# A change to a kernel

A Trainium2 kernel in raw Bass. Each change is traced through the code before it is run; then its result is given, and at the end why.

## The inputs

From the reference program:

~~~python
kernel_name = 'mk_rec_standalone_d1_rec_r8_705aee'
_drawn_inputs = setup_inputs
def setup_inputs(seed: int=0):
    np.random.seed(seed)
    _w = jnp.asarray
    def _rec_inputs():
        import jax
        import jax.numpy as jnp
        _rk = jax.random.key(seed)
        r_input = jax.random.randint(jax.random.fold_in(_rk, 1), (512, 200), 23, 149997, jnp.int32)
        return r_input
    r_input = _rec_inputs()
    def _L0_rec_setup():
        import jax, jax.numpy as jnp
        import numpy as np
        NTOKEN = 18750
        NINP = 64
        NHID = 2 * NINP
        NEDGE = 300000
        B, L = (64, 200)
        def gcn_conv(x, W, b, src, dst, n):
            h = x @ W
            deg = jnp.zeros((n,), h.dtype).at[dst].add(1.0) + 1.0
            dinv = jax.lax.rsqrt(deg)
            norm = dinv[src] * dinv[dst]
            agg = jax.ops.segment_sum(h[src] * norm[:, None], dst, num_segments=n)
            return agg + h * (dinv * dinv)[:, None] + b
        key = jax.random.key(seed)
        ks = jax.random.split(key, 8)
        def xavier(k, shape):
            scale = (2.0 / (shape[0] + shape[1])) ** 0.5
            return scale * jax.random.normal(k, shape, jnp.float32)
        emb = xavier(ks[0], (NTOKEN, NINP)).at[0].set(0.0)
        W1 = xavier(ks[1], (NINP, NHID))
        b1 = jnp.zeros((NHID,), jnp.float32)
        W2 = xavier(ks[2], (NHID, NINP))
        b2 = jnp.zeros((NINP,), jnp.float32)
        edge_index = jax.random.randint(ks[3], (2, NEDGE), 0, NTOKEN, dtype=jnp.int32).astype(jnp.int64)
        inp = jax.random.randint(ks[4], (B, L), 0, NTOKEN, dtype=jnp.int32).astype(jnp.int64)
        input_timestamp = jax.random.randint(ks[5], (B, L), 0, 37500, dtype=jnp.int32).astype(jnp.int64)
        return {'emb': emb, 'W1': W1, 'b1': b1, 'W2': W2, 'b2': b2, 'input': inp, 'input_timestamp': input_timestamp, 'edge_index': edge_index}
    _L0_rec_all = _L0_rec_setup()
    _L0_rec_in = {k: v for k, v in _L0_rec_all.items() if k in ('emb', 'W1', 'b1', 'W2', 'b2', 'input_timestamp', 'edge_index')}
    del _L0_rec_all
    return {'r_input': r_input, 'L0_rec_emb': _L0_rec_in['emb'], 'L0_rec_W1': _L0_rec_in['W1'], 'L0_rec_b1': _L0_rec_in['b1'], 'L0_rec_W2': _L0_rec_in['W2'], 'L0_rec_b2': _L0_rec_in['b2'], 'L0_rec_input_timestamp': _L0_rec_in['input_timestamp'], 'L0_rec_edge_index': _L0_rec_in['edge_index']}
def setup_inputs(seed=0):
    import zlib
    import numpy as np
    out = dict(_drawn_inputs(seed))
    spreads = {'L0_rec_b1': (0.0, 0.1), 'L0_rec_b2': (0.0, 0.1)}
    factors = {'L0_rec_emb': 8.0, 'L0_rec_W1': 8.0}
    for name, (base, spread) in spreads.items():
        noise = np.random.default_rng([zlib.crc32(name.encode()), seed]).standard_normal(out[name].shape)
        drawn = base * np.exp(spread * noise) if base else spread * noise
        out[name] = jnp.asarray(drawn.astype(out[name].dtype))
    for name, factor in factors.items():
        out[name] = (out[name] * factor).astype(out[name].dtype)
    return out
~~~

## The kernel

This version passes the check below. Parts that the changes do not touch are left out, as marked.

~~~python
from contextlib import ExitStack
import concourse.bass as bass
from concourse import mybir
ALU = mybir.AluOpType
ACT = mybir.ActivationFunctionType
AX = mybir.AxisListType
F32 = mybir.dt.float32
BF16 = mybir.dt.bfloat16
I32 = mybir.dt.int32
I16 = mybir.dt.int16
P = 128
NODES, F, HID, EDGES = 18750, 64, 128, 300000
# ... lines 13 to 15 left out
LAST = NODES - 1
# ... lines 17 to 19 left out
RCOLS = -(-RT // ROUND) * ROUND
FILL = 25
BLOCKS = -(-NODES // P)
BB = 8
NBATCH = 19
PADB = BB * NBATCH
FULLB = NODES // P
TAIL = NODES - FULLB * P
PARTS = 3
ROW = PARTS * F
ARENA = 260 * ROW
CHUNKS, SB = 5, 16
COLS = (1 << SB) // P
ALL = CHUNKS * COLS
# ... lines 34 to 41 left out
HH = 8
TT = 4
HALVES = EC // HH
HU = 6
SUP, SPE, ST = 4, 24, 68
ZB0 = SPE * SUP
ZB = BLOCKS - ZB0
ZT, ZLAST = 18, 10
# ... lines 50 to 53 left out
TQ = -(-PT // P)
BT = 4
FBS = BLOCKS - SUP + 1
FBMAX = (FBS * FBS - 1) * ((1 << 15) + 1)
SBT = ST // BT
NB = SPE * SBT
NPAIR = NB // 2
# ... lines 61 to 63 left out
def gcn_program(nc, r_input, emb, w1, b1, w2, b2, edges, out):
# ... lines 65 to 71 stand in the diff
        def sb(name, shape, dt):
            return ctx.enter_context(nc.sbuf_tensor(name, shape, dt))
        def sem(name):
            return ctx.enter_context(nc.semaphore(name))
        arena = sb("arena", [P, ARENA], BF16)
        xtab = arena[:, 0:PADB * ROW]
        xtab4 = xtab.rearrange("p (b a f) -> p b a f", a=PARTS, f=F)
        acc = arena[:, PADB * ROW:PADB * ROW + 2 * PADB * F].bitcast(F32)
        acc3 = acc.rearrange("p (b f) -> p b f", f=F)
# ... lines 81 to 90 left out
        rel = temp[:, ALL + 2 * TQ * P:ALL + 2 * TQ * P + TQ * P // 2].bitcast(I16)
# ... lines 92 to 107 left out
        grow = steps_oh[:, :, 0:BT * ROW]
        dwin = oh[:, :, :].rearrange("p h e -> p (h e)")[:, 0:2 * BT * SUP * P].rearrange("p (s t e) -> p s t e", s=2, t=BT)
# ... lines 110 to 115 stand in the diff
        sidx = sb("sidx", [P, DT], I32)
        free = res[:, :, :].rearrange("p n f -> p (n f)")
# ... lines 118 to 127 left out
        ends_i = sb("ends_i", [P, TQ], I32)
        ends_h = sb("ends_h", [P, TQ], BF16)
        ends_f = sb("ends_f", [P, TQ], F32)
# ... lines 131 to 138 stand in the diff
        diff = sb("diff", [P, P], F32)
        stepsum = sb("stepsum", [P, PADB], F32)
        colf = sb("colf", [P, P], F32)
        rowf = sb("rowf", [P, 1], F32)
        ident = sb("ident", [P, P], F32)
# ... lines 144 to 149 stand in the diff
        w1t = sb("w1t", [HID, P], F32)
# ... lines 151 to 153 left out
        b2r = sb("b2r", [P, F], F32)
        w12 = sb("w12", [P, P], F32)
        c12 = sb("c12", [P, F], F32)
# ... lines 157 to 170 left out
        lrow = sb("lrow", [P, F], F32)
        fill = zring[:, :, :].rearrange("p u f -> p (u f)")[:, 0:2 * FILL * F].bitcast(F32)
# ... lines 173 to 179 left out
        psum = [ctx.enter_context(nc.psum_tensor(f"ps{i}", [P, 512], F32)) for i in range(8)]
        pg = psum[0:2]
        py = [psum[2:4], psum[4:6]]
        pz = psum[6:8]
        emb_in = sem("emb_in")
# ... lines 185 to 197 left out
        root = sem("root")
# ... lines 199 to 205 stand in the diff
        turned = sem("turned")
        ev_dve = sem("ev_dve")
        ev_act = sem("ev_act")
        key_out = sem("key_out")
        sources_ready = sem("sources_ready")
        rel_ready = sem("rel_ready")
        rel_out = sem("rel_out")
        ends_ready = sem("ends_ready")
        bc = sem("bc")
        sorted_ready = sem("sorted_ready")
        srow_in = [sem(f"srow_in{s}") for s in range(2)]
        s_ready = sem("s_ready")
        gmm = sem("gmm")
        evac = sem("evac")
        d_ready = sem("d_ready")
        ymm = sem("ymm")
        y_evac = sem("y_evac")
        gathered = [sem(f"gathered{u}") for u in range(ZT)]
        zmm = sem("zmm")
        z_evac = sem("z_evac")
# ... lines 226 to 233 left out
        x_mm = sem("x_mm")
# ... lines 235 to 252 stand in the diff
        out_idx = sem("out_idx")
# ... lines 254 to 256 left out
        block = ctx.enter_context(nc.Block())
# ... lines 258 to 264 stand in the diff
        for k in range(1, SB + 1):
# ... lines 266 to 300 left out
        final, spare = cur, other
        SORT_STEPS = done
# ... lines 303 to 306 left out
        EV = [(sum(t[2] for t, d in zip(turns[:n], BY_DVE) if d), sum(t[2] for t, d in zip(turns[:n], BY_DVE) if not d))
              for n in range(len(turns) + 1)]
# ... lines 309 to 314 stand in the diff
            return x.rearrange("p (b f) -> p b f", f=F)
# ... lines 316 to 324 left out
        def _(sp):
            for n, side in ((1, dst_raw), (0, src_raw)):
                sp.dma_start(side[:, 0:EFULL], edges[n][0:EFULL * P].rearrange("(p j) -> p j", p=P)).then_inc(edge_in, 16)
            sp.dma_start(w1s[:, :], w1).then_inc(w_in, 16)
            sp.dma_start(w2s[:, :], w2).then_inc(w_in, 16)
            sp.dma_start(b1s[:, :], b1.rearrange("(h a) -> h a", a=1)).then_inc(w_in, 16)
            sp.dma_start(b2r[:, :], b2.rearrange("(a f) -> a f", a=1).to_broadcast([P, F])).then_inc(w_in, 16)
            sp.dma_start(req[:, :], r_input.rearrange("a b -> (a b)").rearrange("(p t) -> p t", p=P)).then_inc(req_in, 16)
            sp.wait_ge(const, 1)
            for n, side in ((1, dst_raw), (0, src_raw)):
                sp.dma_start(side[0:EREST, EFULL:EFULL + 1],
# ... lines 336 to 368 stand in the diff
            sp.wait_ge(filled, 16)
        @block.gpsimd
        def _(pool):
# ... lines 372 to 377 left out
            for k in range(SB):
# ... lines 379 to 384 left out
                pool.iota(dst, pattern=[d for d in pattern if d[1] > 1], base=0, channel_multiplier=0,
# ... lines 386 to 411 stand in the diff
                    many = pool.value_load(flag[0:1, 0:1], min_val=0, max_val=1)
                with pool.If(many >= 1):
                    pool.wait_ge(x_begin, layer + 1)
                    pool.dma_start(k_a, saved).then_inc(x_keys, 16)
                    with pool.Fori(0, ALL) as t:
# ... lines 417 to 431 stand in the diff
                for q in range(QG):
# ... lines 433 to 438 left out
                for q in range(QG):
                    with pool.If(most > r * ROUND + q * OG):
                        pool.wait_ge(got[q], (r + 1) * (16 * OG))
                        pool.sem_inc(held, 1)
# ... lines 443 to 447 left out
                for q in range(QG):
                    with pool.If(most > r * ROUND + q * OG):
                        pool.wait_ge(put[q], (r + 1) * (16 * OG))
                        pool.sem_inc(held, 1)
                pool.sem_inc(round_done, 1)
        @block.scalar
        def _(act):
            act.wait_ge(nlo_ready, 1)
            act.activation(first_sign[:, :], nlo[:, 0:1], ACT.Sign)
            with act.Fori(0, HALVES // HU) as i:
                for s in range(HU // 3):
# ... lines 459 to 461 left out
                                                   bias=nlo[:, bass.ds(i * (HU * HH) + ((3 * s + 2) * HH + t), 1)])
# ... lines 463 to 482 stand in the diff
                    if what != "from_l":
                        for c in range(turns[n_turn][2]):
                            to = dst[:, c * COLS:(c + 1) * COLS]
                            if k == SB + 1 and c == 4:
                                to = k_e[:, :]
                            if k == SB + 3 and c:
                                to = turns[n_turn][1][:, c * COLS:(c + 1) * COLS]
# ... lines 490 to 514 stand in the diff
                act.wait_ge(picked, 1)
# ... lines 516 to 518 left out
        def _(pe):
            visits = Count(pe, "pe_visits")
            pe.sem_inc(hist_mm, HFREE)
            pe.sem_inc(ymm, FREE)
            pe.sem_inc(zmm, ZT)
            pe.wait_ge(const, 2)
            pe.wait_ge(w_in, 64)
            pe.transpose(psum[6][:, 0:F], w1s[:, :], ident[0:F, 0:F]).then_inc(setup_mm, 1)
# ... lines 527 to 529 left out
            def count_half(bank, h, n, steps=None):
                blk = oh[:, h, P * HH:(P + BLOCKS) * HH].rearrange("p (s j t) -> p s j t", s=HH // TT, t=TT)
# ... lines 532 to 537 left out
                mm.then_inc(hist_mm, 1)
            def count_end(bank):
                pe.matmul(bank[:, 0:BLOCKS], ones[:, :], zero[:, :], start=False, stop=True).then_inc(counted, 1)
# ... lines 541 to 555 left out
            pe.wait_ge(deg_steps, 1)
# ... lines 557 to 562 stand in the diff
                    pe.wait_ge(ev_dve, EV[n][0])
                if EV[n][1]:
                    pe.wait_ge(ev_act, EV[n][1])
                for c in range(units):
                    for q in range(COLS // P):
                        mm = pe.transpose(psum[c][:, q * P:(q + 1) * P],
                                          src[:, c * COLS + q * P:c * COLS + (q + 1) * P], ident[:, :])
                    mm.then_inc(turned, 1)
# ... lines 571 to 576 stand in the diff
                for q in range(4 * c, min(4 * c + 4, TQ)):
                    mm = pe.transpose(psum[c][:, (q - 4 * c) * P:(q - 4 * c + 1) * P], final[:, q * P:(q + 1) * P], ident[:, :])
                mm.then_inc(turned, 1)
            pe.wait_ge(ends_ready, 1)
            for c in range(4):
                for q in range(4 * c, min(4 * c + 4, TQ)):
                    mm = pe.matmul(psum[4 + c][:, (q - 4 * c) * P:(q - 4 * c + 1) * P], ends_h[:, q:q + 1].to_broadcast([P, P]),
                                   ident_h[:, :], start=True, stop=True)
                mm.then_inc(bc, 1)
            pe.wait_ge(ends_ready, 2)
            pe.matmul(psum[0][:, 0:1], ones[:, :], bad_h[:, :], start=True, stop=True).then_inc(bc, 1)
            pe.wait_ge(sorted_ready, 1)
# ... lines 589 to 595 stand in the diff
                        fbp[0:1, j:j + 2], engines=[pe.engine], min_val=0, max_val=FBMAX,
                        skip_runtime_bounds_check_because="every field holds a clamped block number")[1]
                def gather(j, t, k):
# ... lines 599 to 602 left out
                    mm = pe.matmul(pg[t // 2][:, t % 2 * ROW:(t % 2 + 1) * ROW], s_oh[:, j // 2 % 2, k, e:e + P],
                                   arena[:, bass.ds(fb * ROW + k * ROW, ROW)], start=(k == 0), stop=(k == SUP - 1))
                    if t % 2 and k == SUP - 1:
                        mm.then_inc(gmm, 1)
# ... lines 607 to 610 left out
                def z_tiles(j):
                    for n in z_range(j):
                        blk, u = n // ZT, n % ZT
# ... lines 614 to 631 left out
                for j in range(NB):
# ... lines 633 to 638 left out
                    for t in range(BT):
                        if t % 2 == 0:
                            pe.wait_ge(evac, 2 * layer * NB + 2 * j + t // 2 + 1 + FREE)
# ... lines 642 to 645 left out
                with pe.If(many >= 1):
                    with pe.Fori(0, ALL) as t:
                        pe.wait_ge(x_idx, t + (layer * ALL + 1))
                        pe.transpose(psum[7][0:1, 0:P], xdsf[:, 0:1], ident[:, :]).then_inc(x_tr, 1)
                        pe.wait_ge(x_ends, t + (layer * ALL + 1))
                        pe.sem_inc(held, 1)
                        s = pe.value_load(xspan[0:1, 0:1], min_val=0, max_val=PADB - 1)
                        pe.wait_ge(x_got[layer], t * 16 + 16)
                        pe.sem_inc(held, 1)
                        with pe.Fori(0, s + 1) as j:
                            visits.add()
                            pe.wait_ge(x_oh, visits.value())
                            for a in range(PARTS):
                                mm = pe.matmul(psum[6][:, 0:F], xoh, zring[:, 0, a * F:(a + 1) * F],
                                               start=(a == 0), stop=(a == PARTS - 1))
# ... lines 661 to 687 stand in the diff
            chain = Count(dve, "dve_chain")
            blk_reg = dve.alloc_register("dve_block")
            at = [0]
# ... lines 691 to 693 left out
            def link(ins):
                at[0] += 1
                ins.then_inc(step, 1)
                dve.wait_ge(step, at[0])
            def one_hots(lane_of, block_of, half, h, n):
                dve.wait_ge(hist_mm, n)
                both = ((oh[:, h, 0:P * HH], lane_of, P), (oh[:, h, P * HH:(P + BLOCKS) * HH], block_of, BLOCKS))
                for o, d, m in both[0 if lane_of is not None else 1:]:
                    dve.tensor_tensor(o.rearrange("p (s j t) -> p s j t", s=HH // TT, t=TT),
                                      iorep[:, 0:m, :].unsqueeze(1).to_broadcast([P, HH // TT, m, TT]),
                                      d[:, bass.ds(half * HH, HH)].rearrange("p (s t) -> p s t", t=TT).unsqueeze(2)
                                      .to_broadcast([P, HH // TT, m, TT]), ALU.is_equal).then_inc(hist_oh, 1)
            dve.sem_inc(s_ready, FREE)
# ... lines 707 to 813 left out
            link(dve.tensor_tensor(nwt[:, :], dinv[:, :], dinv[:, :], ALU.mult))
            link(dve.tensor_tensor(nwt[:, :], nwt[:, :], deg[:, :], ALU.mult))
            link(dve.tensor_scalar(nwt[:, :], nwt[:, :], -0.5, 1.5, ALU.mult, ALU.add))
# ... lines 817 to 824 stand in the diff
                if n == 0:
# ... lines 826 to 834 left out
                elif n == 2:
# ... lines 836 to 839 left out
                    dve.sem_inc(counts_in, 1)
# ... lines 841 to 928 left out
            dve.wait_ge(step, at[0])
# ... lines 930 to 935 left out
            dve.sem_inc(sorted_ready, 1)
            more = dve.value_load(nmore_i[0:1, 0:1], min_val=1, max_val=MORE)
            with dve.Fori(0, more) as r:
# ... lines 939 to 944 left out
                chain.add()
# ... lines 946 to 967 stand in the diff
                    for k in range(SUP):
                        made = dve.tensor_scalar(s_oh[:, p % 2, k, :], srow[:, p % 2, :], lanes[:, k:k + 1], None, ALU.is_equal)
                    made.then_inc(s_ready, 1)
                def y_out(sl):
# ... lines 972 to 975 left out
                    done.then_inc(y_evac, 1)
                def z_out(blk):
                    dve.tensor_reduce(acc[:, (ZB0 + blk) * F:(ZB0 + blk + 1) * F],
                                      pz[blk % 2][:, 0:ROW].rearrange("p (a f) -> p f a", f=F), AX.X, ALU.add).then_inc(z_evac, 1)
                def taken_out(j0, j1):
                    for sl in range(SPE):
                        if j0 <= (sl + 1) * SBT - 1 < j1:
                            y_out(sl)
# ... lines 984 to 989 stand in the diff
                    taken_out(j - 2, j - 1)
                    for n in z_range(j):
                        dve.tensor_scalar(zoh[:, n % ZT, :], io_h[:, 0:P], dl[:, PT + n:PT + n + 1], None, ALU.is_equal)
                    for t in range(BT):
# ... lines 994 to 999 stand in the diff
                        cb = comp[:, 0:RCOLS].bitcast(I32)
                        rtmp = keys[:, 0:2 * RCOLS]
                        t0, t1 = rtmp[:, 0:RCOLS], rtmp[:, RCOLS:2 * RCOLS]
# ... lines 1003 to 1005 left out
                        link(dve.tensor_scalar(t0, comp[:, 0:RCOLS], 0.0, float(1 << 20), ALU.is_equal, ALU.mult))
                        link(dve.tensor_tensor(ccol[:, 1, :], t0, t1, ALU.add))
# ... lines 1008 to 1015 stand in the diff
                        ins.then_inc(x_chain, 1)
                        dve.wait_ge(x_chain, chain.value())
                    made_x = [layer * 12 * CHUNKS]
                    def prepared(ins):
# ... lines 1020 to 1032 stand in the diff
                        prepared(dve.tensor_scalar(t3, t0, float(SUP * P), float(-SUP * P), ALU.mult, ALU.add))
                        prepared(dve.tensor_tensor(t0.bitcast(F32), t2, t3, ALU.add))
# ... lines 1035 to 1041 left out
                    dve.sem_inc(held, 1)
                    with dve.Fori(0, ALL) as t:
                        then(dve.tensor_copy(xsrc[:, :], k_a[:, bass.ds(t, 1)].bitcast(I32)))
                        then(dve.tensor_copy(xdsf[:, :], k_b[:, bass.ds(t, 1)]))
                        dve.sem_inc(x_idx, 1)
                        dve.wait_ge(x_tr, t + (layer * ALL + 1))
                        dve.sem_inc(held, 1)
# ... lines 1049 to 1053 left out
                        dve.sem_inc(x_ends, 1)
                        dve.sem_inc(held, 1)
                        first = dve.value_load(xends_i[0:1, 0:1], min_val=0, max_val=PADB - 1)
                        s = dve.value_load(xspan[0:1, 0:1], min_val=0, max_val=PADB - 1)
                        with dve.Fori(0, s + 1) as j:
# ... lines 1059 to 1063 left out
                            dve.wait_ge(x_mm, visits.value())
# ... lines 1065 to 1088 stand in the diff
    import concourse.bacc as bacc
# ... lines 1090 to 1100 left out
~~~

## The check

Each version is built for the chip and then run in the instruction-level simulator with its race detector on. The run must end, and the outputs must be finite and agree with the reference within bounds. A version can fail by a data race, a semaphore race, a deadlock, NaN or inf, wrong values, a read of memory that it has not written, or a refusal by the build. The simulator fills memory that was never written with NaN and refuses most reads of bytes that still belong to an earlier tile.

## Change 1, to the kernel above

~~~diff
--- before.py
+++ after.py
@@ -65,7 +65,7 @@
     table = nc.dram_tensor("table", (PADB * P, ROW), BF16, kind="Internal").ap()
     srel = nc.dram_tensor("srel", (1, TQ * P * P), I16, kind="Internal").ap()
     saved = nc.dram_tensor("saved", (P, ALL), F32, kind="Internal").ap()
-    last = nc.dram_tensor("last", (1, F), F32, kind="Internal").ap()
+    table1 = nc.dram_tensor("table1", (BLOCKS * P, ROW), BF16, kind="Internal").ap()
     nodes = nc.dram_tensor("nodes", (NODES, F), F32, kind="Internal").ap()
     ctx = ExitStack()
     with ctx:
@@ -110,6 +110,7 @@
         zring = sb("zring", [P, ZT, ROW], BF16)
         zoh = sb("zoh", [P, ZT, P], BF16)
         res = sb("res", [P, 2, BB * F], F32)
+        zt = res
         io_h = sb("io_h", [P, SUP * P], I16)
         lanes = sb("lanes", [P, SUP], F32)
         dl = sb("dl", [P, ALL], F32)
@@ -131,8 +132,7 @@
         fbp = sb("fbp", [1, TQ * P // BT], I32)
         fbq = sb("fbq", [1, TQ * P // BT], I32)
         half = sgn_l[:, :, :].rearrange("p n j -> p (n j)").bitcast(F32)
-        stage, zt = (half[:, n * 2 * BB * F:(n + 1) * 2 * BB * F].rearrange("p (n f) -> p n f", n=2) for n in range(2))
-        tnode = arena[:, PADB * ROW + 2 * PADB * F:PADB * ROW + 2 * PADB * F + 2 * BB * F].bitcast(F32)
+        xpart = half[:, 0:SUP * ROW].bitcast(BF16).rearrange("p (n k a f) -> p n k a f", n=2, k=SUP, a=PARTS)
         dinv = sb("dinv", [P, PADB], F32)
         deg = sb("deg", [P, PADB], F32)
         nwt = sb("nwt", [P, PADB], F32)
@@ -144,6 +144,7 @@
         ident_h = sb("ident_h", [P, P], BF16)
         ones = sb("ones", [P, P], BF16)
         onesf = sb("onesf", [P, P], F32)
+        minus_h = onesf[:, 0:P // 2].bitcast(BF16)
         zero = sb("zero", [P, BLOCKS], BF16)
         first_sign = sb("first_sign", [P, 1], F32)
         w1s = sb("w1s", [F, HID], F32)
@@ -199,7 +200,6 @@
         scaled = sem("scaled")
         hi_done = sem("hi_done")
         mid_done = sem("mid_done")
-        res_done = sem("res_done")
         lo_done = sem("lo_done")
         tab_out = sem("tab_out")
         k_stage = sem("k_stage")
@@ -235,18 +235,27 @@
         x_chain = sem("x_chain")
         held = sem("held")
         setup_mm = sem("setup_mm")
-        node_st = sem("node_st")
         node_tr = sem("node_tr")
         node_zt = sem("node_zt")
         node_mm = sem("node_mm")
         node_x = sem("node_x")
-        rows_ready = sem("rows_ready")
+        rest_mm = sem("rest_mm")
+        unit_sum = sem("unit_sum")
+        unit_x = sem("unit_x")
+        unit_hi = sem("unit_hi")
+        unit_res = sem("unit_res")
+        unit_mid = sem("unit_mid")
+        unit_lo = sem("unit_lo")
+        tab1_out = [sem(f"tab1_out{n}") for n in range(2)]
+        tab_in = sem("tab_in")
+        x_sums = sem("x_sums")
+        x_out = sem("x_out")
+        redone = sem("redone")
         nodes_out = sem("nodes_out")
         counts = sem("counts")
         picked = sem("picked")
         counts_in = sem("counts_in")
         count_tr = sem("count_tr")
-        last_out = sem("last_out")
         last_in = sem("last_in")
         fill_ready = sem("fill_ready")
         filled = sem("filled")
@@ -258,7 +267,8 @@
         OH_STEP = 2 * HU - HU // 3
         HFREE = 8
         FREE = 2
-        PIECES = [(0, 37), (37, 74), (74, 110), (110, FULLB)]
+        PIECES = [(0, 37), (37, 74), (74, 110), (110, BLOCKS)]
+        AFTER = [-1] * 6 + [1, 3, 5, 7, 8, 9, 10, 11, 12, 13, 14, 15, 16]
         steps = [("sign", 0, k_b, k_a, 0, ALL)]
         turns = []
         done, cur, other = 1, k_a, k_b
@@ -309,6 +319,16 @@
         def z_range(j):
             return range(DT * j // NB, DT * (j + 1) // NB)
         Z_LAST = [[j for j in range(NB) if min(blk * ZT + ZT, DT) - 1 in z_range(j)][0] for blk in range(ZB)]
+        UNITS = [(sl * SUP, SUP, (sl + 1) * SBT + 1) for sl in range(SPE)]
+        UNITS += [(ZB0 + n, min(2, ZB - n), Z_LAST[min(n + 1, ZB - 1)] + 2) for n in range(0, ZB, 2)]
+        UNITS = sorted(UNITS, key=lambda unit: unit[2])
+        NU = len(UNITS)
+        assert NU % 2 == 0
+        UNITS = [(b, n, min(at, NB)) for b, n, at in UNITS]
+        NODES_OUT = sum((b < FULLB) + (b + n > FULLB) for b, n, _ in UNITS)
+        LAG = 9
+        def units_at(j):
+            return [(u, b, n) for u, (b, n, at) in enumerate(UNITS) if at == j]
         def z_used(layer, u):
             return layer * (DT // ZT + (1 if u < DT % ZT else 0))
         def b3(x):
@@ -336,33 +356,55 @@
                              edges[n][EFULL * P:EDGES].rearrange("(p a) -> p a", a=1)).then_inc(edge_in, 16)
             sp.dma_start(acc3[:, 0:FULLB, :], emb[0:FULLB * P, :].rearrange("(b p) f -> p b f", p=P)).then_inc(emb_in, 16)
             sp.dma_start(acc3[0:TAIL, FULLB, :], emb[FULLB * P:NODES, :]).then_inc(emb_in, 16)
+            for g in range(NBATCH):
+                sp.wait_ge(lo_done, g + 1)
+                sp.dma_start(table[g * BB * P:(g + 1) * BB * P, :].rearrange("(b p) f -> p b f", p=P),
+                             xtab[:, g * BB * ROW:(g + 1) * BB * ROW].rearrange("p (b f) -> p b f", f=ROW)).then_inc(tab_out, 16)
+            sp.wait_ge(k_stage, SORT_STEPS)
+            sp.dma_start(saved, final).then_inc(key_out, 16)
+            sp.wait_ge(rel_ready, 1)
+            sp.dma_start(srel.rearrange("a (q r e) -> r (a q) e", r=P, e=P),
+                         rel.rearrange("p (q e) -> p q e", e=P)).then_inc(rel_out, 16)
+            sp.wait_ge(key_out, 16)
+            sp.wait_ge(rel_out, 16)
+            sp.wait_ge(sorted_ready, 1)
+            def unit_out(layer, u, b, n):
+                if layer == 0:
+                    sp.wait_ge(unit_lo, u + 1)
+                    sp.dma_start(table1[b * P:(b + n) * P, :].rearrange("(b p) f -> p b f", p=P),
+                                 xpart[:, u % 2, 0:n, :, :].rearrange("p b a f -> p b (a f)")).then_inc(tab1_out[u % 2], 16)
+                else:
+                    sp.wait_ge(unit_x, NU + u + 1)
+                    whole = min(n, FULLB - b)
+                    if whole:
+                        sp.dma_start(nodes[b * P:(b + whole) * P, :].rearrange("(b p) f -> p b f", p=P),
+                                     acc3[:, b:b + whole, :]).then_inc(nodes_out, 16)
+                    if whole < n:
+                        sp.dma_start(nodes[FULLB * P:NODES, :], acc3[0:TAIL, FULLB, :]).then_inc(nodes_out, 16)
             for layer in range(2):
-                for g in range(NBATCH):
-                    sp.wait_ge(lo_done, layer * NBATCH + g + 1)
-                    sp.dma_start(table[g * BB * P:(g + 1) * BB * P, :].rearrange("(b p) f -> p b f", p=P),
-                                 xtab[:, g * BB * ROW:(g + 1) * BB * ROW].rearrange("p (b f) -> p b f", f=ROW)).then_inc(tab_out, 16)
-                if layer == 0:
-                    sp.wait_ge(k_stage, SORT_STEPS)
-                    sp.dma_start(saved, final).then_inc(key_out, 16)
-                    sp.wait_ge(rel_ready, 1)
-                    sp.dma_start(srel.rearrange("a (q r e) -> r (a q) e", r=P, e=P),
-                                 rel.rearrange("p (q e) -> p q e", e=P)).then_inc(rel_out, 16)
-                    sp.wait_ge(key_out, 16)
-                    sp.wait_ge(rel_out, 16)
-                    sp.wait_ge(sorted_ready, 1)
+                lag = LAG if layer == 0 else 4
                 for p in range(NPAIR):
+                    for j in (2 * p - 7, 2 * p - 6):
+                        for unit in units_at(j - lag):
+                            unit_out(layer, *unit)
                     sp.wait_ge(s_ready, layer * NPAIR + p + FREE - 1)
                     sp.dma_start(srow[:, p % 2, :],
                                  srel[0:1, p * 2 * BT * P:(p + 1) * 2 * BT * P].to_broadcast([P, 2 * BT * P])
                                  ).then_inc(srow_in[p % 2], 16)
-            sp.wait_ge(rows_ready, 1)
-            sp.dma_start(last, acc3[(LAST % P):(LAST % P) + 1, LAST // P, :]).then_inc(last_out, 16)
-            sp.wait_ge(last_out, 16)
-            sp.dma_start(lrow[:, :], last.to_broadcast([P, F])).then_inc(last_in, 16)
-            for n, (blk0, blk1) in enumerate(PIECES):
-                sp.wait_ge(rows_ready, n + 2)
-                sp.dma_start(nodes[blk0 * P:blk1 * P, :].rearrange("(b p) f -> p b f", p=P), acc3[:, blk0:blk1, :]).then_inc(nodes_out, 16)
-            sp.dma_start(nodes[FULLB * P:NODES, :], acc3[0:TAIL, FULLB, :]).then_inc(nodes_out, 16)
+                for j in range(2 * NPAIR - 7, NB + lag + 1):
+                    for unit in units_at(j - lag):
+                        unit_out(layer, *unit)
+                if layer == 0:
+                    for n in range(2):
+                        sp.wait_ge(tab1_out[n], 16 * (NU // 2))
+                    sp.wait_ge(ymm, NB + FREE)
+                    sp.wait_ge(redone, 1)
+                    for lo, up in PIECES:
+                        sp.dma_start(xtab[:, lo * ROW:up * ROW].rearrange("p (b f) -> p b f", f=ROW),
+                                     table1[lo * P:up * P, :].rearrange("(b p) f -> p b f", p=P)).then_inc(tab_in, 16)
+            sp.wait_ge(nodes_out, 16 * NODES_OUT)
+            sp.wait_ge(redone, 2)
+            sp.dma_start(lrow[:, :], nodes[LAST:LAST + 1, :].to_broadcast([P, F])).then_inc(last_in, 16)
             rows = out.rearrange("a b f -> (a b) f").rearrange("(p r t) f -> p r (t f)", p=P, t=FILL)
             sp.wait_ge(fill_ready, 1)
             sp.dma_start(rows, fill.unsqueeze(1).to_broadcast([P, RT // FILL, FILL * F])).then_inc(filled, 16)
@@ -386,26 +428,18 @@
                           allow_small_or_imprecise_dtypes=True).then_inc(iotas, 1)
             many = None
             for layer in range(2):
-                for g in range(NBATCH):
-                    b = layer * NBATCH + g
-                    x, xt = acc3[:, g * BB:(g + 1) * BB, :], xtab4[:, g * BB:(g + 1) * BB, :, :]
-                    pool.wait_ge(hi_done, b + 1)
-                    if b >= 2:
-                        pool.wait_ge(mid_done, b - 1)
-                        pool.wait_ge(lo_done, b - 1)
-                    pool.tensor_tensor(b3(res[:, b % 2, :]), x, xt[:, :, 0, :], ALU.subtract).then_inc(res_done, 1)
-                    if layer == 0:
-                        pool.wait_ge(res_done, b + 1)
-                        pool.wait_ge(mid_done, b + 1)
-                        pool.tensor_tensor(xt[:, :, 2, :], b3(res[:, b % 2, :]), xt[:, :, 1, :], ALU.subtract).then_inc(lo_done, 1)
-                pool.wait_ge(tab_out, 16 * NBATCH * (layer + 1))
+                rows_of = (table, table1)[layer]
                 if layer == 0:
+                    pool.wait_ge(tab_out, 16 * NBATCH)
                     pool.wait_ge(sources_ready, 1)
+                else:
+                    for n in range(2):
+                        pool.wait_ge(tab1_out[n], 16 * (NU // 2))
                 for n in range(DT):
                     u = n % ZT
                     pool.wait_ge(zmm, layer * DT + n + 1)
                     pool.indirect_dma_start(
-                        out=zring[:, u, :], out_offset=None, in_=table,
+                        out=zring[:, u, :], out_offset=None, in_=rows_of,
                         in_offset=bass.IndirectOffsetOnAxis(ap=sidx[:, n:n + 1], axis=0)).then_inc(gathered[u], 16)
                 if layer == 0:
                     pool.wait_ge(sorted_ready, 1)
@@ -417,15 +451,31 @@
                         pool.wait_ge(x_idx, t + (layer * ALL + 1))
                         pool.sem_inc(held, 1)
                         pool.indirect_dma_start(
-                            out=zring[:, 0, :], out_offset=None, in_=table,
+                            out=zring[:, 0, :], out_offset=None, in_=rows_of,
                             in_offset=bass.IndirectOffsetOnAxis(ap=xsrc[:, 0:1], axis=0)).then_inc(x_got[layer], 16)
+                    pool.wait_ge(x_sums, layer + 1)
+                    if layer == 0:
+                        for n in range(2):
+                            pool.wait_ge(tab1_out[n], 16 * (NU // 2))
+                        for lo, up in PIECES:
+                            pool.dma_start(table1[lo * P:up * P, :].rearrange("(b p) f -> p b f", p=P),
+                                           xtab[:, lo * ROW:up * ROW].rearrange("p (b f) -> p b f", f=ROW)).then_inc(x_out, 16)
+                        pool.wait_ge(x_out, 64)
+                    else:
+                        pool.wait_ge(nodes_out, 16 * NODES_OUT)
+                        for lo, up in PIECES:
+                            up = min(up, FULLB)
+                            pool.dma_start(nodes[lo * P:up * P, :].rearrange("(b p) f -> p b f", p=P), acc3[:, lo:up, :]).then_inc(x_out, 16)
+                        pool.dma_start(nodes[FULLB * P:NODES, :], acc3[0:TAIL, FULLB, :]).then_inc(x_out, 16)
+                        pool.wait_ge(x_out, 144)
                     pool.nop()
+                pool.sem_inc(redone, 1)
             result = out.rearrange("a b f -> (a b) f")
             pool.wait_ge(counts, 1)
             most = pool.value_load(nreq[0:1, 0:1], min_val=0, max_val=RT)
             rounds = pool.value_load(nreq[0:1, 1:2], min_val=1, max_val=RCOLS // ROUND)
             pool.sem_inc(round_done, 1)
-            pool.wait_ge(nodes_out, 16 * (len(PIECES) + 1))
+            pool.wait_ge(nodes_out, 16 * NODES_OUT)
             with pool.Fori(0, rounds) as r:
                 pool.wait_ge(out_idx, r + 1)
                 pool.sem_inc(held, 1)
@@ -463,20 +513,27 @@
                     last_step.then_inc(hist_steps, 1)
             act.wait_ge(deg_ready, 1)
             act.activation(nwt[:, :], deg[:, :], ACT.Sqrt).then_inc(root, 1)
-            def high(b):
-                g = b % NBATCH
-                if b < NBATCH:
-                    act.wait_ge(scaled, 1)
-                else:
-                    act.wait_ge(node_x, g + 1)
-                act.activation(xtab4[:, g * BB:(g + 1) * BB, 0, :], acc3[:, g * BB:(g + 1) * BB, :], ACT.Copy).then_inc(hi_done, 1)
-            def middle(b):
-                g = b % NBATCH
-                act.wait_ge(res_done, b + 1)
-                act.activation(xtab4[:, g * BB:(g + 1) * BB, 1, :], b3(res[:, b % 2, :]), ACT.Copy).then_inc(mid_done, 1)
-            for g in range(NBATCH):
-                high(g)
-                middle(g)
+            def weigh(g):
+                blocks = range(g * BB, (g + 1) * BB)
+                parts = xtab4[:, g * BB:(g + 1) * BB, :, :]
+                act.wait_ge(node_tr, g + 1)
+                act.activation(zt[:, g % 2, :], psum[5][:, :], ACT.Copy).then_inc(node_zt, 1)
+                act.wait_ge(node_mm, g + 1)
+                for q, blk in enumerate(blocks):
+                    made = act.activation(acc3[:, blk, :], psum[6][:, q * F:(q + 1) * F], ACT.Copy, scale=dinv[:, blk:blk + 1])
+                made.then_inc(node_x, 1)
+                act.wait_ge(node_x, g + 1)
+                act.activation(parts[:, :, 0, :], acc3[:, g * BB:(g + 1) * BB, :], ACT.Copy).then_inc(hi_done, 1)
+                act.wait_ge(rest_mm, 2 * g + 1)
+                act.activation(parts[:, :, 1, :], b3(psum[5][:, :]), ACT.Copy).then_inc(mid_done, 1)
+                act.wait_ge(rest_mm, 2 * g + 2)
+                act.activation(parts[:, :, 2, :], b3(psum[6][:, :]), ACT.Copy).then_inc(lo_done, 1)
+            def weigh_after(n):
+                for g in range(NBATCH):
+                    if AFTER[g] == n:
+                        weigh(g)
+            act.wait_ge(scaled, 1)
+            weigh_after(-1)
             n_turn = 0
             for what, k, src, dst, before, wide in steps:
                 if what in ("from_l", "from_t", "units"):
@@ -490,25 +547,25 @@
                             act.wait_ge(turned, TURNED[n_turn] + c + 1)
                             sign = float(SIGNS[k][c]) if what == "units" else 1.0
                             act.activation(to, psum[c][:, 0:COLS], ACT.Copy, scale=sign).then_inc(ev_act, 1)
+                    weigh_after(n_turn)
                     n_turn += 1
             for layer in range(2):
-                for j in range(NB):
-                    act.wait_ge(ymm, layer * NB + j - 1 + FREE)
-                    for h in range(2):
-                        act.wait_ge(gmm, 2 * layer * NB + 2 * j + h + 1)
-                        act.activation(grow[:, j % 2, h * 2 * ROW:(h + 1) * 2 * ROW], pg[h][:, 0:2 * ROW],
-                                       ACT.Copy).then_inc(evac, 1)
-                if layer == 0:
-                    for g in range(NBATCH + 2):
-                        if g < NBATCH:
-                            act.wait_ge(node_tr, g + 1)
-                            if g >= 2:
-                                act.wait_ge(node_mm, g - 1)
-                            act.activation(zt[:, g % 2, :], psum[g % 2][:, :], ACT.Copy).then_inc(node_zt, 1)
-                        if 1 <= g < NBATCH + 1:
-                            high(NBATCH + g - 1)
-                        if g >= 2:
-                            middle(NBATCH + g - 2)
+                for j in range(NB + LAG):
+                    if j < NB:
+                        act.wait_ge(ymm, layer * NB + j - 1 + FREE)
+                        for h in range(2):
+                            act.wait_ge(gmm, 2 * layer * NB + 2 * j + h + 1)
+                            act.activation(grow[:, j % 2, h * 2 * ROW:(h + 1) * 2 * ROW], pg[h][:, 0:2 * ROW],
+                                           ACT.Copy).then_inc(evac, 1)
+                    if layer == 0:
+                        for u, b, n in units_at(j - 3):
+                            act.wait_ge(unit_x, u + 1)
+                            if u >= 2:
+                                act.wait_ge(tab1_out[u % 2], 16 * (u // 2))
+                            act.activation(xpart[:, u % 2, 0:n, 0, :], acc3[:, b:b + n, :], ACT.Copy).then_inc(unit_hi, 1)
+                        for u, b, n in units_at(j - 5):
+                            act.wait_ge(unit_res, u + 1)
+                            act.activation(xpart[:, u % 2, 0:n, 1, :], b3(res[:, u % 2, 0:n * F]), ACT.Copy).then_inc(unit_mid, 1)
             act.wait_ge(counts, 1)
             rounds = act.value_load(nreq[0:1, 1:2], min_val=1, max_val=RCOLS // ROUND)
             with act.Fori(0, rounds) as r:
@@ -557,6 +614,32 @@
             pe.matmul(psum[4][:, 0:BLOCKS], diff[:, :], stepsum[:, 0:BLOCKS], start=True, stop=True).then_inc(setup_mm, 1)
             pe.wait_ge(deg_ready, 1)
             pe.matmul(psum[6][:, 0:BLOCKS], onesf[:, :], deg[:, 0:BLOCKS], start=True, stop=True).then_inc(setup_mm, 1)
+            def weigh(g):
+                x = acc[:, g * BB * F:(g + 1) * BB * F]
+                parts = xtab4[:, g * BB:(g + 1) * BB, :, :]
+                if g:
+                    pe.wait_ge(lo_done, g)
+                for q in range(BB // 2):
+                    mm = pe.transpose(psum[5][:, q * P:(q + 1) * P], x[:, q * P:(q + 1) * P], ident[:, :])
+                mm.then_inc(node_tr, 1)
+                pe.wait_ge(node_zt, g + 1)
+                for q in range(BB // 2):
+                    mm = pe.matmul(psum[6][:, q * P:(q + 1) * P], zt[:, g % 2, q * P:(q + 1) * P], w12[:, :], start=True, stop=True)
+                mm.then_inc(node_mm, 1)
+                pe.wait_ge(hi_done, g + 1)
+                pe.matmul(psum[5][:, :], ident[:, :], x, start=True, stop=False)
+                pe.matmul(b3(psum[5][:, :]), minus_h, parts[:, :, 0, :], start=False, stop=True).then_inc(rest_mm, 1)
+                pe.wait_ge(mid_done, g + 1)
+                pe.matmul(psum[6][:, :], ident[:, :], x, start=True, stop=False)
+                pe.matmul(b3(psum[6][:, :]), minus_h, parts[:, :, 0, :], start=False, stop=False)
+                pe.matmul(b3(psum[6][:, :]), minus_h, parts[:, :, 1, :], start=False, stop=True).then_inc(rest_mm, 1)
+            def weigh_after(n):
+                for g in range(NBATCH):
+                    if AFTER[g] == n:
+                        weigh(g)
+            pe.wait_ge(emb_in, 32)
+            pe.wait_ge(scaled, 1)
+            weigh_after(-1)
             for n, (ready, src, units) in enumerate(turns):
                 pe.wait_ge(k_stage, ready)
                 if EV[n][0]:
@@ -571,6 +654,7 @@
                 if n == RND0 + 1:
                     pe.wait_ge(counts_in, 1)
                     pe.transpose(psum[7][0:1, 2 * P:3 * P], cnt[:, 0:1], ident[:, :]).then_inc(count_tr, 1)
+                weigh_after(n)
             pe.wait_ge(k_stage, SORT_STEPS)
             pe.wait_ge(ev_act, EV[-1][1])
             for c in range(4):
@@ -589,7 +673,7 @@
             many = pe.value_load(flag[0:1, 0:1], min_val=0, max_val=1)
             for layer in range(2):
                 if layer:
-                    pe.wait_ge(lo_done, 2 * NBATCH)
+                    pe.wait_ge(tab_in, 16 * len(PIECES))
                 packed = [None, None]
                 def windows(j):
                     packed[0:2] = nc.values_load_multi_w_load_instructions(
@@ -661,27 +745,6 @@
                             mm.then_inc(x_mm, 1)
                         pe.nop()
                     pe.nop()
-                if layer == 0:
-                    def rows_t(g):
-                        pe.wait_ge(node_st, g + 1)
-                        if g >= 2:
-                            pe.wait_ge(node_zt, g - 1)
-                        for q in range(BB // 2):
-                            mm = pe.transpose(psum[g % 2][:, q * P:(q + 1) * P], stage[:, g % 2, q * P:(q + 1) * P], ident[:, :])
-                        mm.then_inc(node_tr, 1)
-                    def rows_mm(g):
-                        pe.wait_ge(node_zt, g + 1)
-                        if g >= 2:
-                            pe.wait_ge(node_x, g - 1)
-                        for q in range(BB // 2):
-                            mm = pe.matmul(psum[2 + g % 2][:, q * P:(q + 1) * P], zt[:, g % 2, q * P:(q + 1) * P], w12[:, :],
-                                           start=True, stop=True)
-                        mm.then_inc(node_mm, 1)
-                    rows_t(0)
-                    for g in range(NBATCH):
-                        if g + 1 < NBATCH:
-                            rows_t(g + 1)
-                        rows_mm(g)
         @block.vector
         def _(dve):
             visits = Count(dve, "dve_visits")
@@ -817,8 +880,7 @@
             link(dve.tensor_tensor(dinv[:, :], dinv[:, :], nwt[:, :], ALU.mult))
             note(dve.memset(dinv[:, BLOCKS:PADB], 0.0))
             link(dve.tensor_scalar(dinv[:, FULLB:BLOCKS], rowf[:, :], float(TAIL), dinv[:, FULLB:BLOCKS], ALU.is_lt, ALU.mult))
-            dve.wait_ge(emb_in, 32)
-            link(dve.tensor_tensor(acc3, acc3, dinv[:, :].unsqueeze(2).to_broadcast([P, PADB, F]), ALU.mult))
+            link(dve.tensor_scalar(minus_h, ident[:, :], -1.0, None, ALU.mult))
             dve.sem_inc(scaled, 1)
             def requests(n):
                 t0, t1 = (ccol[:, q, 0:RT] for q in range(2))
@@ -946,22 +1008,6 @@
                 dve.tensor_copy(comp[:, bass.ds(r * 8 + DONE8, 8)], top8[:, :]).then_inc(x_chain, 1)
                 dve.wait_ge(x_chain, chain.value())
             many = dve.value_load(flag[0:1, 0:1], min_val=0, max_val=1)
-            def node_stage(g):
-                d3 = dinv[:, g * BB:(g + 1) * BB].unsqueeze(2).to_broadcast([P, BB, F])
-                if g >= 2:
-                    dve.wait_ge(node_tr, g - 1)
-                dve.tensor_tensor(b3(stage[:, g % 2, :]), acc3[:, g * BB:(g + 1) * BB, :], d3, ALU.mult).then_inc(node_st, 1)
-            def node_next(g):
-                d3 = dinv[:, g * BB:(g + 1) * BB].unsqueeze(2).to_broadcast([P, BB, F])
-                dve.wait_ge(node_mm, g + 1)
-                if g:
-                    dve.wait_ge(node_x, g)
-                link(dve.tensor_tensor(b3(tnode[:, :]), b3(psum[2 + g % 2][:, :]), c12[:, :].unsqueeze(1).to_broadcast([P, BB, F]), ALU.add))
-                dve.tensor_tensor(acc3[:, g * BB:(g + 1) * BB, :], b3(tnode[:, :]), d3, ALU.mult).then_inc(node_x, 1)
-            def node_low(g):
-                xt = xtab4[:, g * BB:(g + 1) * BB, :, :]
-                dve.wait_ge(mid_done, NBATCH + g + 1)
-                dve.tensor_tensor(xt[:, :, 2, :], b3(res[:, (NBATCH + g) % 2, :]), xt[:, :, 1, :], ALU.subtract).then_inc(lo_done, 1)
             for layer in range(2):
                 def s_build(p):
                     dve.wait_ge(srow_in[p % 2], 16 * (layer * NPAIR // 2 + p // 2 + 1))
@@ -984,6 +1030,36 @@
                     for blk in range(ZB):
                         if j0 <= Z_LAST[blk] < j1:
                             z_out(blk)
+                def units_step(j):
+                    for u, b, n in units_at(j - 1):
+                        sums = sum(sl * SUP <= b for sl in range(SPE)) if b < ZB0 else 0
+                        if sums:
+                            dve.wait_ge(y_evac, layer * SPE + sums + FREE)
+                        else:
+                            dve.wait_ge(z_evac, layer * ZB + b + n - ZB0 + FREE)
+                        add = c12 if layer == 0 else b2r
+                        for blk in range(b, b + n):
+                            made = dve.scalar_tensor_tensor(out=acc3[:, blk, :], in0=acc3[:, blk, :], scalar=dinv[:, blk:blk + 1],
+                                                            in1=add[:, :], op0=ALU.mult, op1=ALU.add)
+                        made.then_inc(unit_x if layer else unit_sum, 1)
+                    if layer:
+                        return
+                    for u, b, n in units_at(j - 2):
+                        dve.wait_ge(unit_sum, u + 1)
+                        dve.tensor_tensor(acc3[:, b:b + n, :], acc3[:, b:b + n, :],
+                                          dinv[:, b:b + n].unsqueeze(2).to_broadcast([P, n, F]), ALU.mult).then_inc(unit_x, 1)
+                    for u, b, n in units_at(j - 4):
+                        dve.wait_ge(unit_hi, u + 1)
+                        if u >= 2:
+                            dve.wait_ge(unit_mid, u - 1)
+                            dve.wait_ge(unit_lo, u - 1)
+                        dve.tensor_tensor(b3(res[:, u % 2, 0:n * F]), acc3[:, b:b + n, :], xpart[:, u % 2, 0:n, 0, :],
+                                          ALU.subtract).then_inc(unit_res, 1)
+                    for u, b, n in units_at(j - 6):
+                        dve.wait_ge(unit_mid, u + 1)
+                        dve.wait_ge(unit_res, u + 1)
+                        dve.tensor_tensor(xpart[:, u % 2, 0:n, 2, :], b3(res[:, u % 2, 0:n * F]), xpart[:, u % 2, 0:n, 1, :],
+                                          ALU.subtract).then_inc(unit_lo, 1)
                 s_build(0)
                 for j in range(NB):
                     dve.wait_ge(ymm, layer * NB + j - 1 + FREE)
@@ -994,6 +1070,7 @@
                         made = dve.tensor_scalar(dwin[:, j % 2, t, :], io_h[:, :], dl[:, j * BT + t:j * BT + t + 1],
                                                  None, ALU.is_equal)
                     made.then_inc(d_ready, 1)
+                    units_step(j)
                     if j % 2 == 0 and j // 2 + 1 < NPAIR:
                         s_build(j // 2 + 1)
                     if layer and j == NB - 1:
@@ -1008,8 +1085,8 @@
                         dve.sem_inc(picked, 1)
                 dve.wait_ge(ymm, (layer + 1) * NB + FREE)
                 taken_out(NB - 2, NB)
-                dve.wait_ge(y_evac, (layer + 1) * SPE + FREE)
-                dve.wait_ge(z_evac, (layer + 1) * ZB + FREE)
+                for j in range(NB, NB + LAG):
+                    units_step(j)
                 with dve.If(many >= 1):
                     def then(ins):
                         chain.add()
@@ -1020,13 +1097,20 @@
                         made_x[0] += 1
                         ins.then_inc(x_prep, 1)
                         dve.wait_ge(x_prep, made_x[0])
+                    if layer == 0:
+                        for n in range(2):
+                            dve.wait_ge(tab1_out[n], 16 * (NU // 2))
+                    else:
+                        dve.wait_ge(nodes_out, 16 * NODES_OUT)
+                    then(dve.tensor_tensor(acc3, xtab4[:, :, 0, :], xtab4[:, :, 1, :], ALU.add))
+                    then(dve.tensor_tensor(acc3, acc3, xtab4[:, :, 2, :], ALU.add))
                     dve.sem_inc(x_begin, 1)
                     dve.wait_ge(x_keys, 16 * (layer + 1))
                     dve.sem_inc(held, 1)
                     for c in range(CHUNKS):
                         key = k_a[:, c * COLS:(c + 1) * COLS].bitcast(I32)
                         to = k_b[:, c * COLS:(c + 1) * COLS]
-                        t0, t1, t2, t3 = (x[:, q, :].bitcast(I32) for x in (stage, zt) for q in range(2))
+                        t0, t1, t2, t3 = (half[:, q * COLS:(q + 1) * COLS].bitcast(I32) for q in range(4))
                         prepared(dve.tensor_scalar(t0, key, 24, None, ALU.logical_shift_right))
                         prepared(dve.tensor_scalar(t1.bitcast(F32), t0, float(HIGH), None, ALU.is_lt))
                         prepared(dve.tensor_scalar(t2, key, SUP * P - 1, None, ALU.bitwise_and))
@@ -1065,24 +1149,20 @@
                             rows_of = acc[:, bass.ds(at_blk * F, F)]
                             then(dve.tensor_tensor(rows_of, psum[6][:, 0:F], rows_of, ALU.add))
                         dve.nop()
+                    by_root = dinv[:, :].unsqueeze(2).to_broadcast([P, PADB, F])
+                    then(dve.tensor_tensor(acc3, acc3, by_root, ALU.mult))
+                    then(dve.tensor_tensor(acc3, acc3, (b2r if layer else c12)[:, :].unsqueeze(1).to_broadcast([P, PADB, F]), ALU.add))
+                    if layer == 0:
+                        then(dve.tensor_tensor(acc3, acc3, by_root, ALU.mult))
+                        for a in range(PARTS):
+                            then(dve.tensor_copy(xtab4[:, :, a, :], acc3))
+                            if a < PARTS - 1:
+                                then(dve.tensor_tensor(acc3, acc3, xtab4[:, :, a, :], ALU.subtract))
+                    dve.sem_inc(x_sums, 1)
                     dve.nop()
-                if layer == 0:
-                    for g in range(NBATCH + 3):
-                        if g < NBATCH:
-                            node_stage(g)
-                        if 1 <= g < NBATCH + 1:
-                            node_next(g - 1)
-                        if g >= 3:
-                            node_low(g - 3)
-            for n, (blk0, blk1) in enumerate([(FULLB, BLOCKS)] + PIECES):
-                m = blk1 - blk0
-                if n == 1:
-                    dve.wait_ge(last_in, 16)
-                    link(dve.tensor_copy(fill.rearrange("p (t f) -> p t f", f=F), lrow[:, :].unsqueeze(1).to_broadcast([P, FILL, F])))
-                    dve.sem_inc(fill_ready, 1)
-                link(dve.tensor_tensor(acc3[:, blk0:blk1, :], acc3[:, blk0:blk1, :], dinv[:, blk0:blk1].unsqueeze(2).to_broadcast([P, m, F]), ALU.mult))
-                link(dve.tensor_tensor(acc3[:, blk0:blk1, :], acc3[:, blk0:blk1, :], b2r[:, :].unsqueeze(1).to_broadcast([P, m, F]), ALU.add))
-                dve.sem_inc(rows_ready, 1)
+            dve.wait_ge(last_in, 16)
+            link(dve.tensor_copy(fill.rearrange("p (t f) -> p t f", f=F), lrow[:, :].unsqueeze(1).to_broadcast([P, FILL, F])))
+            dve.sem_inc(fill_ready, 1)
 _INS = ["r_input", "L0_rec_emb", "L0_rec_W1", "L0_rec_b1", "L0_rec_W2", "L0_rec_b2", "L0_rec_edge_index"]
 def kernel(**inputs):
     import numpy as np
~~~

### Trace

1. The hunks, in order.
- `last` leaves, DRAM `table1` (147*128 rows) enters. `zt = res`. `stage` and `tnode` leave, and `xpart` is a bf16 view of `half`. `minus_h` is a bf16 view of `onesf`.
- Semaphores: `res_done`, `node_st`, `rows_ready` and `last_out` leave; `rest_mm`, `unit_*`, `tab1_out[2]`, `tab_in`, `x_sums`, `x_out` and `redone` enter.
- `PIECES` now ends at BLOCKS. `AFTER`, `UNITS`, `LAG` are new.
- Sync: per-unit stores to `table1` or `nodes`, then a reload of `xtab`.
- GpSimd: the residual loop leaves; gathers use `rows_of`; the rare branch rewrites its results.
- Scalar and PE: `weigh(g)` on psum[5] and psum[6] between sort turns; the old node phase leaves.
- Vector: `minus_h` replaces the scaling of acc; `units_step` enters; the rare branch and the tail change.

2. Algebra. The reference is A(A X W1 + b1)W2 + b2 with no nonlinearity. The new order forms dinv*(X w12), sums, multiplies by dinv, adds `c12`, and multiplies by dinv again for layer 1; layer 1 ends with dinv and `b2r`. This matches if `c12` is b1 W2, which the old use (`c12` added after w12) also implies. Padded rows have dinv 0, so their table rows are 0.

3. Does `weigh` cover 19 batches in the same order on both engines? `AFTER` has 6 + 13 = 19 entries. Both sides call `weigh_after(-1)` and then once per turn, Scalar after its evacuations and PE after its transposes. Inside: PE transposes into psum[5] (`node_tr`), Scalar copies to `zt` (`node_zt`), PE fills psum[6] (`node_mm`), Scalar writes acc (`node_x`) and part 0 (`hi_done`). PE then refills psum[5], whose only reader finished before `node_zt`. After `mid_done` it refills psum[6], read before `node_x`. The next batch waits `lo_done >= g`. The turns use psum[0..4] and the count uses psum[7]. No cycle appears.

4. Are the residual groups legal and accurate? Psum[5] gets ident*x with start=True, then minus_h*hi without start, over the same 512 columns. Each matmul pairs like dtypes. The bank then holds x - hi; psum[6] holds x - hi - mid. One group is open per bank, so no clear touches another group.

5. Who writes the operands of the first `weigh`? Vector writes `minus_h` and dinv before `scaled`, which PE and Scalar both wait on. PE also waits `emb_in` 32 before reading acc. The old Vector multiply read all acc3 including padding, so the padding was initialised by then; `scaled` carries that order. PE read `onesf` in the deg matmul under setup_mm; Vector's wait on it is among the left-out lines.

6. The bc matmuls write psum[4..7]. Could Scalar still read psum[6] for g=18, after turn 16? PE waits `ev_act >= EV[-1][1]`. The Scalar code has a case for `k == SB + 3`, a late merge, so an evacuation after turn 16 is indicated. The exact turn count is left out.

7. Unit numbers: NB = 24*17 = 408, NPAIR = 204, ZB = 147-96 = 51. There are 24 four-block units and 26 z units, so NU = 50, even. Taking DT = 50*18+10 = 910, the final order is u=46 (sl 22) at 392, u=47 (z 48) at 405, u=48 (sl 23) and u=49 (z 50) at 409, capped to 408.

8. Is each sum evacuated before its unit? Slot sl=0 is complete at j=16; `taken_out(j-2, j-1)` runs y_out at j=18, and its unit has at=18, so `units_step(19)` handles it. For a z block, Z_LAST+2 gives the same. For sl=23, `taken_out(406, 408)` runs after the loop and the unit at step 409. `y_evac` is waited at 24+FREE, the old final value.

9. Can Vector wait on itself? Residual u runs at T+4 and waits `unit_lo >= u-1`, so the low part of u-2 (step T'+6) must precede: T-T' must be at least 3. Among three successive units two are of one kind, normally 16 or 17 apart. At the end, u=49 against 47 gives 408-405 = 3: residual 49 at 412, low 47 at 411. It closes by one step. u=48 against 46 is 16 apart.

10. Scalar writes `xpart` of u at T+3 after `tab1_out[u%2] >= 16*(u//2)`. For u=49 that is 384, 24 stores (u=1..47). Sync stores unit u-2 in its j = T'+9 slot; the preceding srow needs only Vector step about T'+8, which needs Scalar step about T'+6. T+3 >= T'+6 holds. For the end, Sync's tail loop covers 401..417, and the last unit sits at 417. Vector's tail runs to step 416, with last low part at 414.

11. Can two increments meet one wait? Store u cannot issue before hi of u, which waited for store u-2 in full, so each tab1_out slot has one DMA in flight. `tab_in`, `nodes_out` and `x_out` are waited at full totals: 64, 800 and 64 then 144. NODES_OUT: the unit b=146 has whole=0 and one tail store; the other 49 have one each, so 50.

12. Layer change: Sync waits all `tab1_out`, `ymm` of NB and `redone` 1, then reloads; PE waits `tab_in` 64. Pool waits both `tab1_out` totals before gathering from `table1`. Blocks 147..151 of xtab keep their zeros. Layer 1 overwrites acc only after Scalar's layer-0 reads signalled `unit_hi` and Vector's residual reads signalled `unit_res`, both of which Vector waited for. Does layer 0 of PE still wait for xtab? Sync waits `lo_done` 19 before any srow, and s_ready follows srow_in.

13. Aliases: `xpart` is 768 fp32 columns of `half`, and t0..t3 take 2048, the size stage and zt had. In the rare branch they follow all stores. `res` now lives through the sort and layer 0, while `free` also views it; the users of `free` and other views of `sgn_l` are left out. `fill` over zring follows `last_in`, behind all nodes stores and thus the last z evacuation. `lrow` comes from nodes after 800.

14. Weighing: the riskiest new access is residual u=49 over `res` and `xpart`, closed by `dve.wait_ge(unit_lo, u - 1)` with a spacing of exactly 3. No printed line yields a fault. The remaining risk is an alias of `res`, `sgn_l` or `onesf`, or the turn count behind step 6, which would be a data race. The forecast is a pass.

Verdict before the run: it passes the check (chance of passing: 77 in 100).

### Result

The version passed the check. It also gave the right result on a Trainium2 chip.

## Why change 1 passed

A near version failed with a semaphore race:

~~~text
SemaphoreRace: SP (I-612) increments semaphore 183:tab1_out from 752 to 768 and is not ordered after Activation (I-12565)'s wait for it >= 752, which can be met by SP (I-610) (incremented it to 752) and also by this update: on hardware the wait may pass after either.
~~~

From that version to this one (the hunks that bear on the fault; 6 others are left out):

~~~diff
--- before.py
+++ after.py
@@ -247,5 +247,5 @@
         unit_mid = sem("unit_mid")
         unit_lo = sem("unit_lo")
-        tab1_out = sem("tab1_out")
+        tab1_out = [sem(f"tab1_out{n}") for n in range(2)]
         tab_in = sem("tab_in")
         x_sums = sem("x_sums")
@@ -372,5 +373,5 @@
                     sp.wait_ge(unit_lo, u + 1)
                     sp.dma_start(table1[b * P:(b + n) * P, :].rearrange("(b p) f -> p b f", p=P),
-                                 xpart[:, u % 2, 0:n, :, :].rearrange("p b a f -> p b (a f)")).then_inc(tab1_out, 16)
+                                 xpart[:, u % 2, 0:n, :, :].rearrange("p b a f -> p b (a f)")).then_inc(tab1_out[u % 2], 16)
                 else:
                     sp.wait_ge(unit_x, NU + u + 1)
@@ -558,5 +562,5 @@
                             act.wait_ge(unit_x, u + 1)
                             if u >= 2:
-                                act.wait_ge(tab1_out, 16 * (u - 1))
+                                act.wait_ge(tab1_out[u % 2], 16 * (u // 2))
                             act.activation(xpart[:, u % 2, 0:n, 0, :], acc3[:, b:b + n, :], ACT.Copy).then_inc(unit_hi, 1)
                         for u, b, n in units_at(j - 5):
~~~

The place most easily broken is the reuse of the two `xpart` slots. Scalar may write part 0 of unit u only after the store of unit u-2 has left that slot.

The near version counted all stores on one semaphore and waited `16 * (u - 1)`. The message's 752 is 16*47, so u = 48, which needs stores 0 to 46. The update from 752 to 768 is the 48th store, unit 47. Nothing ordered it after the wait or after the increments that the wait counted, so both stores could be in flight, and their increments could mix.

Here the store increments `tab1_out[u % 2]` and Scalar waits `tab1_out[u % 2] >= 16 * (u // 2)`. For u = 48 that is 384, the 24 even stores 0 to 46. The next store on that semaphore is unit 48 itself. It follows `unit_lo`, hence `unit_hi`, hence this wait. Unit 47 counts on the other semaphore.

The rule behind the message: no update that is ordered neither after the wait nor after the increments that the wait counted may also meet the wait. The Trainium skill's page "DMA: Bandwidth & Descriptors" gives the hardware ground: two DMAs in flight on one semaphore can satisfy a count before the earlier has fully landed. The remaining waits on the pair take each full total, 16*25 = 400. This version also gave the right result on the chip.

The trace in hindsight. Step 11 decided it: "each tab1_out slot has one DMA in flight". Steps 9 and 10 show the waits can be met; their counts of 3 steps, 384 and 401..417 recount correctly.

Step 13 is right where it says "`xpart` is 768 fp32 columns". `half[:, 0:SUP * ROW]` is 4*192 = 768 columns, below the 2048 of the old `stage` and `zt`.

Step 7 took DT = 910 from an assumption, as its definition is left out. Steps 5, 6 and 13 rested partly on left-out lines: the wait before `onesf` is overwritten, the turn count, and the users of `free` and `sgn_l`. The pass settles these doubts for the simulator only on the paths it ran; whether the `many` branch ran is not shown.

To carry over. When DMA stores from a two-slot buffer can overlap, check that each slot's reuse wait counts on its own semaphore or takes the full total of the stores issued so far, and that the next store on that semaphore is ordered after the wait or after the increments that the wait counted.
